# A change to a kernel

A Trainium2 kernel in raw Bass. Each change is traced through the code before it is run; then its result is given, and at the end why.

## The inputs

The reference program's inputs, by name, type and shape:

~~~text
x: float32 [1250, 1024]
src: int32 [40000]
dst: int32 [40000]
L0_gnn_W: float32 [1024, 1024]
L0_gnn_b: float32 [1024]
L0_ffn_Wm: float32 [1024, 1024]
L0_ffn_bm: float32 [1024]
L0_ffn_expert_emb: float32 [128, 16]
L0_ffn_W1: float32 [16, 128, 64]
L0_ffn_b1: float32 [16, 64]
L0_ffn_W2: float32 [16, 64, 128]
L0_ffn_b2: float32 [16, 128]
L0_ffn_Wo: float32 [1024, 1024]
L0_ffn_bo: float32 [1024]
L1_gnn_W: float32 [1024, 1024]
L1_gnn_a: float32 [1, 2048]
L1_ffn_router_w: float32 [1024, 8]
L1_ffn_w1: float32 [1024, 512]
L1_ffn_b1: float32 [512]
L1_ffn_w2: float32 [512, 1024]
L1_ffn_b2: float32 [1024]
L2_gnn_W: float32 [1024, 1024]
L2_gnn_b: float32 [1024]
L2_ffn_W_in: float32 [1024, 512]
L2_ffn_b_in: float32 [512]
L2_ffn_W_out: float32 [512, 1024]
L2_ffn_b_out: float32 [1024]
L3_gnn_rms_w: float32 [1024]
L3_gnn_W_down: float32 [1024, 256]
L3_gnn_Wl: float32 [256, 256]
L3_gnn_Wr: float32 [256, 256]
L3_gnn_att: float32 [4, 64]
L3_gnn_W_up: float32 [256, 1024]
L3_ffn_sg_w: float32 [256, 1024]
L3_ffn_su_w: float32 [256, 1024]
L3_ffn_sd_w: float32 [1024, 256]
L3_ffn_router_w: float32 [8, 1024]
L3_ffn_routing_bias: float32 [8]
L3_ffn_wg: float32 [8, 256, 1024]
L3_ffn_wu: float32 [8, 256, 1024]
L3_ffn_wd: float32 [8, 1024, 256]
~~~

## The kernel

This version passes the check below. Parts that the changes do not touch are left out, as marked.

~~~python
from contextlib import ExitStack
import concourse.bass as bass
from concourse import mybir
F32 = mybir.dt.float32
F16 = mybir.dt.float16
BF16 = mybir.dt.bfloat16
U16 = mybir.dt.uint16
I32 = mybir.dt.int32
ALU = mybir.AluOpType
ACT = mybir.ActivationFunctionType
AX_X = mybir.AxisListType.X
RMAX = bass.bass_isa.ReduceOp.max
P = 128
# ... lines 14 to 16 left out
DIM = 1024
E3 = 8
HID = 256
EDGES = 40000
T = -(-NODES // P)
NP = T * P
K = DIM // P
# ... lines 24 to 27 left out
NC = ET // CHUNK
HALF = 512
# ... lines 30 to 34 left out
R = 32
WINS = NP // R + 2
SPAN = EDGES // NC
U = 8
AWAY = 1.0e38
TILES = 30
def ds(i, n=1):
    return bass.ds(i, n)
# ... lines 43 to 46 left out
def pairs(e, n, body, first=2, last=0):
# ... lines 48 to 55 left out
def singles(e, n, body, first=1, last=0):
# ... lines 57 to 63 left out
def program(nc, A, out):
# ... lines 65 to 71 left out
    with ctx:
        def sb(name, shape, dt):
            return ctx.enter_context(nc.sbuf_tensor(name, shape, dt))
        def sem(name):
            return ctx.enter_context(nc.semaphore(name))
        def view(region, start, shape, dt):
            n = 1
            for s in shape:
                n *= s
            words = -(-n * SIZE[dt] // 4)
            ap = region[:, start // 4:start // 4 + words]
            if dt is not F32:
                ap = ap.bitcast(dt)[:, 0:n]
            if len(shape) == 2:
                ap = ap.rearrange("p (a b) -> p a b", a=shape[0])
# ... lines 87 to 95 stand in the diff
        work = sb("work", [P, NP], F32)
        bias = sb("bias", [P, NP], F32)
        cols = sb("cols", [P, 3 * K + 4], F32)
        xT_h = view(turned, 0, [K, NP], F16)
        xT_l = view(turned, K * NP * 2, [K, NP], BF16)
        h_h = view(hidden, 0, [T, DIM], F16)
        h_l = view(hidden, T * DIM * 2, [T, DIM], BF16)
        w_h = view(weights, 0, [K, DIM], F16)
        w_l = view(weights, K * DIM * 2, [K, DIM], BF16)
# ... lines 105 to 124 left out
        at = 2 * K * N3 * 4
# ... lines 126 to 157 left out
        visit_f = view(work, 1088, [3], F32)
        visit_i = view(work, 1104, [3], I32)
# ... lines 160 to 182 left out
        deg3 = small([T, 3], F32)
        deg_in = small([T], F32)
# ... lines 185 to 240 left out
        adj_words = adj_u16.bitcast(F32)
# ... lines 242 to 249 left out
        def area(which, shape, dt):
            base, begin, end = region[which]
            n = 1
            for s in shape:
                n *= s
            region[which] = (base, begin + -(-n * SIZE[dt] // 4) * 4, end)
            assert region[which][1] <= end
            return view(base, begin, shape, dt)
# ... lines 258 to 287 left out
        side = [area("weights", [4], F32) for _ in range(U)]
        row_now = [area("weights", [1], F32) for _ in range(U)]
        least_now = [area("weights", [1], F32) for _ in range(U)]
        least_two = [area("weights", [2], F32) for _ in range(U)]
        least_in = [area("weights", [1], F32) for _ in range(2)]
        drop = [area("weights", [2], F32) for _ in range(U)]
        decay = [area("weights", [2], F32) for _ in range(U)]
        least_sides = area("weights", [2], F32)
        residue = area("adj", [2], F32)
        residue_i = area("adj", [1], I32)
# ... lines 298 to 308 stand in the diff
        rows_f = hidden[:, :].rearrange("p (t n) -> p t n", t=T)
        slots_f = [view(hidden, b * 4096, [DIM], F32) for b in range(2)]
        slots_h = [v.bitcast(F16)[:, 0:DIM] for v in slots_f]
        slots_l = [v.bitcast(BF16)[:, DIM:2 * DIM] for v in slots_f]
        slotT_h = [view(hidden, 8192 + b * 4096, [K, P], F16) for b in range(2)]
        slotT_l = [view(hidden, 10240 + b * 4096, [K, P], BF16) for b in range(2)]
        y_now = [view(hidden, 16384 + b * 4096, [DIM], F32) for b in range(2)]
# ... lines 316 to 330 left out
        before = area("bias", [P], F16)
# ... lines 332 to 334 left out
        place_i = area("bias", [2 * T], I32)
        tiles_f = area("bias", [8], F32)
        tiles_i = area("bias", [2, 8], I32)
        tiles_end = area("bias", [8], F32)
        slots_before = area("bias", [8], F32)
# ... lines 340 to 346 stand in the diff
        route_bias = late([8], F32)
        bank = ctx.enter_context(nc.psum_tensor("bank", [P, 8, HALF], F32))
# ... lines 349 to 356 left out
        s_hits = sem("edge_bounds_step")
        s_hot = sem("onehots_made")
# ... lines 359 to 366 stand in the diff
        s_out_free = sem("product_free")
        s_hh = sem("high_part_kept")
# ... lines 369 to 372 left out
        s_rstd = sem("rstd_done")
        s_xhat = sem("xhat_done")
# ... lines 375 to 381 stand in the diff
        s_row = sem("row_split")
        s_cnt = sem("outs_counted")
# ... lines 384 to 431 left out
        s_aux = sem("layer3_constants")
        s_lr = sem("xl_xr_kept")
# ... lines 434 to 440 stand in the diff
        s_init = sem("states_begun")
        s_in = [sem(f"visit{b}_loaded") for b in range(U)]
# ... lines 443 to 464 left out
        s_gu = sem("gate_up_ready")
# ... lines 466 to 469 left out
        s_slots = [sem(f"slots{b}_loaded") for b in range(2)]
# ... lines 471 to 480 left out
        s_ylo = sem("first_rows_gathered")
        s_yhi = [sem(f"second_rows{b}_gathered") for b in range(4)]
        s_add = sem("rows_added")
        s_met = sem("waits_met")
        s_store = sem("x_stored")
        LOADS = [
# ... lines 487 to 511 left out
        SPLIT = n - sum(l[4] * max(1, l[5] // HALF) for l in LOADS if isinstance(l[3], str))
        def load_weights(e, store, first, end):
# ... lines 514 to 516 left out
            if store:
                wait(e, s_w, n)
            for name, dram, high, low, blocks, columns, free in LOADS[begin:names.index(end) if end else None]:
# ... lines 520 to 522 left out
                src = dram.rearrange("(k p) n -> p k n", p=P)
# ... lines 524 to 526 left out
                def body(h, name=name, n=n, skipped=skipped, high=high, low=low, src=src, width=width, per=per):
                    for b in range(2):
                        k, c = (h, b * width) if per == 2 else (h * 2 + b, 0)
                        m = n + h * 2 + b
                        part = (slice(None), ds(k, 1), slice(c, c + width))
                        flat = stage[:, b, 0:width]
                        if store:
                            e.wait_ge(s_stage[b], (h + n // 2 + 1) * 16)
                        if store and isinstance(low, str) and low == "max":
                            e.tensor_reduce(high[:, h * 2 + b:h * 2 + b + 1], flat, AX_X, ALU.max,
                                            apply_absolute_value=True).then_inc(s_w, 1)
                        elif store and isinstance(low, str):
                            q = h * 6 + b * 3 + (0 if low == "row" else 3 * K)
                            scale = w_row if low == "row" else w_quant[:, ds(F // P + k)].broadcast_to([P, width])
                            e.tensor_tensor(flat, flat, scale, ALU.mult).then_inc(s_wq, 1)
                            e.wait_ge(s_wq, q + 1)
                            e.tensor_tensor(flat, flat, magic[:, 0:1].broadcast_to([P, width]), ALU.add).then_inc(s_wq, 1)
                            e.wait_ge(s_wq, q + 2)
                            e.tensor_tensor(high[part], flat, magic[:, 0:1].broadcast_to([P, width]), ALU.subtract).then_inc(s_wq, 1)
                            e.wait_ge(s_wq, q + 3)
                            e.sem_inc(s_w, 1)
                        elif store:
                            if name == "L3_gnn_W_down":
                                e.tensor_tensor(flat, flat, cols[:, k:k + 1].broadcast_to([P, width]), ALU.mult).then_inc(s_rms, 1)
                                e.wait_ge(s_rms, k + 1)
                            e.tensor_copy(high[part], flat).then_inc(s_wh, 1)
                            e.wait_ge(s_wh, h * 2 + (b + 1 + skipped))
                            e.tensor_tensor(low[part], flat, high[part], ALU.subtract).then_inc(s_w, 1)
                        else:
                            wait(e, s_w, m - 1)
                            e.dma_start(flat, src[part]).then_inc(s_stage[b], 16)
                steps = blocks * per // 2
                singles(e, steps, body, first=steps if name in ("maxima_in", "maxima_out", "L2_ffn_W_out", "L3_gnn_W_down") else 1)
                n += blocks * per
        def wait_own(e, what, value):
            wait(e, what, value)
            if not isinstance(value, int):
                e.wait_ge(s_const, 1)
        def window_bounds(e, w):
            return (e.value_load(bounds[0:1, ds(w)], min_val=0, max_val=NC - 1),
                    e.value_load(bounds[0:1, ds(w + T)], min_val=1, max_val=NC))
# ... lines 568 to 616 stand in the diff
                body((0, 0), j, lambda back: back <= j)
            with e.Fori(0, middle) as h:
                for j in range(2):
# ... lines 620 to 625 left out
        def tile(i, j, back=0, each=1, more=0):
            return i[0] * (2 * each) + ((i[1] * 2 + j - back) * each + more)
# ... lines 628 to 647 left out
        def _(sp):
            sp.dma_start(edge_i[0:EP, 0, :], A["src"]).then_inc(s_edges, 16)
# ... lines 650 to 663 left out
            sp.dma_start(xr_table[NP:WINS * R, :], leaky[0][0:2 * R, 0, 0:HID]).then_inc(s_table, 16)
# ... lines 665 to 674 left out
            def load_visit(i, j, live):
# ... lines 676 to 682 left out
                sp.dma_start(idx_got[j][0:EP, :], A["src"][:, ds(column * CHUNK, CHUNK)]).then_inc(s_in[j], 16)
# ... lines 684 to 686 left out
                done = sp.snap((k + 65 - times) >> 6)
                sp.reg_mov(chunk, c + done)
                sp.reg_mov(again, (k + 1) * (1 - done))
            visits(sp, load_visit, 0)
            for h in range(4):
                for a in range(2):
                    if not h and not a:
                        sp.wait_ge(s_norm, 1)
# ... lines 695 to 706 stand in the diff
                sp.dma_start(out[ds(i * P, P), :], x[:, ds(i), :].rearrange("p a n -> p (a n)")).then_inc(s_store, 16)
            sp.wait_ge(s_add, 3 * T)
# ... lines 709 to 711 left out
        def _(pool):
# ... lines 713 to 733 left out
            count(src_row, [[1, NP]])
# ... lines 735 to 739 left out
            pool.tensor_copy(identb[:, :], ident[:, :])
            pool.tensor_copy(ident16[:, :], ident[:, :]).then_inc(s_const, 1)
# ... lines 742 to 748 stand in the diff
            pool.partition_all_reduce(low2_all[:, :], low2[:, :], P, RMAX).then_inc(s_mins, 1)
            load_weights(pool, True, "L1_ffn_w1", "maxima_in")
# ... lines 751 to 768 left out
            count(tile_no, [[1, TILES]]).then_inc(s_pool, 1)
# ... lines 770 to 779 left out
            def gather(i, j, live):
                pool.wait_ge(s_in[j], uses(i))
                pool.sem_inc(s_met, 1)
                for q in range(CHUNK):
                    pool.indirect_dma_start(xl_got[j][0:EP, q, :], None, xl_table[:, :],
                                            bass.IndirectOffsetOnAxis(ap=idx_got[j][0:EP, q:q + 1], axis=0),
                                            bounds_check=NP - 1).then_inc(s_got[j], 16)
# ... lines 787 to 801 stand in the diff
            for i in range(T):
                pool.indirect_dma_start(y_lo[i], None, slot_table[:, :], bass.IndirectOffsetOnAxis(ap=place_i[:, i:i + 1], axis=0),
                                        bounds_check=TILES * P - 1).then_inc(s_ylo, 16)
            middle = pool.value_load(meta[0:1, TILES + 8:TILES + 9], min_val=8, max_val=TILES // 2 - 3)
            pool.wait_ge(s_ys, middle * 32 + 64)
            pool.sem_inc(s_met, 1)
            for i in range(T):
                if i >= 4:
                    pool.wait_ge(s_add, T + 2 * (i - 4) + 2)
                pool.indirect_dma_start(y_hi[i], None, slot_table[:, :], bass.IndirectOffsetOnAxis(ap=place_i[:, T + i:T + i + 1], axis=0),
                                        bounds_check=TILES * P - 1).then_inc(s_yhi[i % 4], 16)
        @block.scalar
        def _(act):
# ... lines 815 to 829 left out
            def project_scaled(i, j, idx, scale):
                wait_own(act, s_out, idx * T + i + 1)
                act.activation(h_h[:, ds(i), :], ps_out[j], ACT.Copy, scale=scale[:, ds(i)]).then_inc(s_hh, 1)
            for name, at, n in (("L0_ffn_bm", 0, K), ("L0_ffn_b1", K, K), ("L1_ffn_b1", 2 * K, F // P),
                                ("L2_ffn_b_in", 2 * K + F // P, F // P)):
                act.dma_start(cols[:, at:at + n], A[name]).then_inc(s_cols, 16)
            wait_own(act, s_const, 1)
            act.dma_start(number_table, numbers).then_inc(s_visits_out, 16)
# ... lines 838 to 847 stand in the diff
            def norm_project(i, j, more=True):
                if more:
# ... lines 850 to 852 left out
            pairs(act, T - 2, norm_project, first=0)
# ... lines 854 to 884 left out
            wait_own(act, s_out, 2 * T)
# ... lines 886 to 897 left out
            act.activation(gT[0], bank[:, 0:3, :].rearrange("p a b -> p (a b)")[:, 0:NP], ACT.Copy).then_inc(s_gate, 1)
            def experts(hp, first=False):
                for jj in range(6):
# ... lines 901 to 909 left out
                    def high(j):
# ... lines 911 to 938 left out
            def project1(i, j):
                wait_own(act, s_out, i + (3 * T + 1))
# ... lines 941 to 951 left out
            def coef1_high(i, j):
                wait_own(act, s_cz, i + 1)
                if not isinstance(i, int) or i >= 2:
                    wait_own(act, s_out, i + (4 * T - 1))
# ... lines 956 to 1000 left out
            def coef2_high(i, j):
                if not isinstance(i, int) or i >= 2:
                    wait_own(act, s_out, i + (7 * T - 1))
# ... lines 1004 to 1018 left out
            act.sem_inc(s_turn_h, T)
# ... lines 1020 to 1049 left out
            def project3(i, j):
                wait_own(act, s_out, i + (9 * T + 1))
                act.activation(lr[:, ds(i), :], ps_out[j][:, 0:HALF], ACT.Copy).then_inc(s_lr, 1)
                act.activation(tab_h[:, ds(i)], ps_out[j][:, 0:HALF].rearrange("p (a s n) -> p a s n", a=1, s=2), ACT.Copy).then_inc(s_tabh, 1)
# ... lines 1054 to 1086 left out
            def out3(i, j):
# ... lines 1088 to 1090 left out
                act.activation(row_hi[:, ds(i), :], xhat[:, :].unsqueeze(1), ACT.Copy).then_inc(s_rowh, 1)
# ... lines 1092 to 1095 left out
            for unit3 in range(U3):
                f, c = unit3 // 3, unit3 % 3
                a, n = THIRD[c]
                act.wait_ge(s_gu, unit3 + 1)
# ... lines 1100 to 1108 left out
            def move(i, j, live):
# ... lines 1110 to 1113 left out
                if live(1):
                    wait_own(act, s_y, tile(i, j, 1, 1, 1))
                    wait_own(act, s_ys, tile(i, j, 1, 16, -16))
                    act.activation(y_now[b][:, 0:HALF], bank[:, 4 + 2 * b, :], ACT.Copy).then_inc(s_yh, 1)
# ... lines 1118 to 1133 left out
        def _(dve):
            step = [0]
            def link(ins):
                step[0] += 1
                ins.then_inc(s_v, 1)
                dve.wait_ge(s_v, step[0])
# ... lines 1140 to 1159 left out
            dve.sem_inc(s_hits, 1)
            done = dve.alloc_register("onehots")
            dve.reg_mov(done, 0)
            with dve.Fori(0, T) as w:
                first, end = window_bounds(dve, w)
                with dve.Fori(first, end) as c:
                    m = dve.snap(done)
                    for b in range(CHUNK):
                        dve.wait_ge(s_hot_free, m + (b + 1))
                        dve.tensor_scalar(src_hot[b][0:EP, :], src_row[0:EP, :], edge_f[0:EP, 0, ds(c * CHUNK + b)], None, ALU.is_equal)
                        dve.tensor_scalar(dst_hot[b][0:EP, :], dst_row[0:EP, :], edge_f[0:EP, 1, ds(c * CHUNK + b)],
                                          win_neg[0:EP, ds(w)], ALU.subtract, ALU.is_equal).then_inc(s_hot, 1)
                    dve.reg_add(done, done, CHUNK)
            dve.wait_ge(s_visits_out, 32)
            dve.tensor_copy(dst16[0:NC, :], span_i[0:NC, :])
            dve.tensor_reduce(visit_f[0:NC, 0:1], span_f[0:NC, :], AX_X, ALU.min)
            dve.tensor_copy(visit_f[0:NC, 2:3], chunk_no[0:NC, :])
            link(dve.tensor_reduce(spans[0:NC, 0:1], span_f[0:NC, :], AX_X, ALU.max))
            link(dve.tensor_tensor(spans[0:NC, 1:2], spans[0:NC, 0:1], visit_f[0:NC, 0:1], ALU.subtract))
            link(dve.tensor_copy(spans_i[0:NC, 0:1], spans[0:NC, 1:2]))
# ... lines 1180 to 1192 stand in the diff
            dve.tensor_copy(low_blocks[:, :], span[:, 1:2]).then_inc(s_most, 1)
            dve.wait_ge(s_sq, 1)
            dve.reciprocal(dinv_in[:, :], dinv_in[:, :]).then_inc(s_dinv, 1)
            def stats(i, base, updated):
# ... lines 1197 to 1199 left out
                dve.bn_stats(bn[:, 0, :], x[:, ds(i), 0:HALF].rearrange("p a n -> p (a n)"))
                dve.bn_stats(bn[:, 1, :], x[:, ds(i), HALF:DIM].rearrange("p a n -> p (a n)")).then_inc(s_bn, 1)
# ... lines 1202 to 1204 left out
            def normalise(i, base):
# ... lines 1206 to 1209 left out
                dve.tensor_scalar(xhat[:, :], x[:, ds(i), :], mv[:, 0:1], rstd[:, :], ALU.subtract, ALU.mult).then_inc(s_xhat, 1)
            def keep_turned_low(i, base):
                dve.wait_ge(s_turn_h, base + i + 1)
                dve.tensor_tensor(xT_l[:, :, ds(i * P, P)], ps_turn, xT_h[:, :, ds(i * P, P)], ALU.subtract).then_inc(s_turn, 1)
# ... lines 1214 to 1218 left out
            def norm_project(i, j, more=True):
# ... lines 1220 to 1224 left out
                dve.scalar_tensor_tensor(h_l[:, ds(i), :], ps_out[j], dinv_in[:, ds(i)], h_h[:, ds(i), :],
                                         ALU.mult, ALU.subtract).then_inc(s_out_free, 1)
# ... lines 1227 to 1229 left out
            def row_low(w):
                dve.wait_ge(s_row_h, w + 1)
                dve.tensor_tensor(row_l, adj[:, ds(w), :], row_h, ALU.subtract).then_inc(s_row, 1)
# ... lines 1233 to 1235 left out
            def count_out(w, j):
# ... lines 1237 to 1239 left out
                dve.tensor_reduce(deg_part[:, 1, :], coef_l[j], AX_X, ALU.add).then_inc(s_cnt, 1)
# ... lines 1241 to 1253 left out
            def gather0(i, j, more=True):
# ... lines 1255 to 1259 left out
                dve.wait_ge(s_out, i + (T + 1))
# ... lines 1261 to 1269 left out
            def up0(f):
                for c, (a, n) in enumerate(THIRD):
                    dve.wait_ge(s_up_h, f * 3 + (c + 1))
                    dve.scalar_tensor_tensor(hT_l[:, ds(f), a:a + n], bank[:, c, 0:n], cols[:, ds(f)], hT_h[:, ds(f), a:a + n],
                                             ALU.add, ALU.subtract).then_inc(s_up_free, 1)
# ... lines 1275 to 1278 left out
            dve.tensor_tensor(emb[1], emb_f, emb[0], ALU.subtract).then_inc(s_emb, 1)
            dve.tensor_tensor(b2[1], b2_f, b2[0], ALU.subtract).then_inc(s_emb, 1)
# ... lines 1281 to 1301 left out
            dve.tensor_tensor(lg, raw, spread(g_m, lg), ALU.subtract).then_inc(s_lg, 1)
# ... lines 1303 to 1315 left out
            dve.tensor_tensor(gT[1], bank[:, 0:3, :].rearrange("p a b -> p (a b)")[:, 0:NP], gT[0], ALU.subtract).then_inc(s_gate, 1)
# ... lines 1317 to 1321 left out
            def comb_low(s, b, c, head):
                a, n = THIRD[c]
                dve.wait_ge(s_comb_h, s + 1)
                dve.tensor_tensor(hT_l[:, ds(head), a:a + n], bank[:, 6 + b, 0:n], hT_h[:, ds(head), a:a + n], ALU.subtract).then_inc(s_comb, 1)
            def experts(hp, first=False, last=False):
                for jj in range(6):
                    s, b, c = hp * 6 + jj, jj % 2, jj % 3
                    a, n = THIRD[c]
                    for j in range(K + 1):
# ... lines 1331 to 1335 left out
                        if j > 0:
                            dve.wait_ge(s_hid_h, u)
                            dve.tensor_tensor(hid[b][1][:, j - 1, 0:n], unit[(jj * K + j - 1) % 3][:, 0:n], hid[b][0][:, j - 1, 0:n],
                                              ALU.subtract).then_inc(s_hid, 1)
# ... lines 1340 to 1352 left out
            def out0(i, j):
                keep_before(i, 2 * T)
                dve.wait_ge(s_out, i + (2 * T + 1))
# ... lines 1356 to 1548 left out
            for f in range(2):
                for c, (a, n) in enumerate(THIRD):
                    dve.wait_ge(s_up_h, 3 * K + 3 * F // P + f * 3 + c + 1)
                    dve.tensor_tensor(xdT[1][:, f, a:a + n], bank[:, c, 0:n], xdT[0][:, f, a:a + n], ALU.subtract).then_inc(s_up_free, 1)
# ... lines 1553 to 1558 left out
            dve.sem_inc(s_blocks, 1)
# ... lines 1560 to 1562 left out
            for i in range(0, T, 2):
                two = slice(i, i + 2)
                dve.wait_ge(s_tabh, i + 2)
                dve.tensor_tensor(tab_l[:, two], lr[:, two, :].rearrange("p t (s n) -> p t s n", s=2), tab_h[:, two], ALU.subtract).then_inc(s_tab, 2)
# ... lines 1567 to 1591 left out
            def prepare(i, j):
                dve.wait_ge(s_in[j], uses(i))
                dve.sem_inc(s_met, 1)
                first = dve.value_load(first_got[j][0:1, 0:1], min_val=0, max_val=NP)
# ... lines 1596 to 1602 left out
            def update_state(i, j, back):
# ... lines 1604 to 1609 left out
                dve.tensor_tensor(added[v % 2], weighed[v].unsqueeze(1).broadcast_to([P, 2, HID // 4 + 1]),
                                  side[v][:, 2:4].unsqueeze(2).broadcast_to([P, 2, HID // 4 + 1]), ALU.mult).then_inc(s_state, 1)
# ... lines 1612 to 1616 left out
            def visit_minima(i, j, back):
# ... lines 1618 to 1621 left out
                dve.sem_inc(s_met, 1)
# ... lines 1623 to 1625 left out
                dve.scalar_tensor_tensor(least_two[v], side[v][:, 0:2], least_in[v % 2], least[:, ds(w, 2)], ALU.add, ALU.min).then_inc(s_least, 1)
                dve.wait_ge(s_least, count(i, j, back, 4, 2))
                dve.tensor_tensor(drop[v], least_two[v], least[:, ds(w, 2)], ALU.subtract).then_inc(s_least, 1)
                dve.tensor_tensor_reduce(least_sides, least_two[v], side[v][:, 0:2], 1.0, BIG, ALU.add, ALU.min, least_now[v]).then_inc(s_least, 1)
                dve.wait_ge(s_least, count(i, j, back, 4, 3))
                dve.tensor_scalar(least[:, ds(w, 2)], least_two[v], 0.0, None, ALU.add).then_inc(s_now, 1)
            def attend(i, j, live):
# ... lines 1633 to 1641 left out
                if live(2):
                    dve.wait_ge(s_pth, visit(i, j, 1))
                    dve.tensor_tensor(pT_l[j % 2][0:EP], bank[0:EP, 6, :], pT_h[j % 2][0:EP], ALU.subtract).then_inc(s_ptl, 1)
# ... lines 1645 to 1652 left out
            dve.tensor_tensor(aggT[1], bank[:, 0:5, :].rearrange("p a b -> p (a b)").rearrange("p (a b) -> p a b", a=2), aggT[0], ALU.subtract).then_inc(s_aggt, 1)
            dve.wait_ge(s_small, 16 * (K + 4))
            link(dve.tensor_copy(q_w[0], q_f))
            dve.tensor_tensor(q_w[1], q_f, q_w[0], ALU.subtract).then_inc(s_router1, 1)
# ... lines 1657 to 1659 left out
            def out3(i, j):
# ... lines 1661 to 1663 left out
                dve.wait_ge(s_out, i + (10 * T + 1))
# ... lines 1665 to 1671 left out
            dve.tensor_tensor(q_l, raw3, route_bias.unsqueeze(1).broadcast_to([P, T, 8]), ALU.add).then_inc(s_lg, 1)
# ... lines 1673 to 1701 left out
            link(dve.tensor_tensor(q_l, bank[:, 3, 0:T * 8].rearrange("p (t e) -> p t e", e=8), slots_before.unsqueeze(1).broadcast_to([P, T, 8]), ALU.add))
            dve.tensor_tensor(q_lo, q_lo, q_l, ALU.mult)
            link(dve.tensor_tensor(q_hi, q_hi, q_l, ALU.mult))
            dve.tensor_reduce(place[:, 0:T], q_lo, AX_X, ALU.add)
            link(dve.tensor_reduce(place[:, T:2 * T], q_hi, AX_X, ALU.add))
            dve.tensor_copy(place_i, place).then_inc(s_route, 1)
            link(dve.tensor_tensor(passed[0:1], tile_no[0:1].unsqueeze(2).broadcast_to([1, TILES, 8]),
# ... lines 1709 to 1714 stand in the diff
            link(dve.tensor_copy(meta[0:1, TILES + 9:TILES + 10], meta_f[0:1, 0:1]))
            link(dve.tensor_scalar(meta[0:1, TILES + 8:TILES + 9], meta[0:1, TILES + 9:TILES + 10], 1, None, ALU.logical_shift_right))
            dve.sem_inc(s_route, 1)
            for unit3 in range(U3):
# ... lines 1719 to 1723 left out
                dve.tensor_tensor(h_all[1][:, f, a:a + n], up_buf[c][:, 0:n], h_all[0][:, f, a:a + n], ALU.subtract).then_inc(s_h3l, 1)
# ... lines 1725 to 1727 left out
            def move(i, j, live):
                b = (j - 1) % 2
                if live(0):
                    dve.wait_ge(s_silu, tile(i, j, 0, 1, U3 + 1))
                    dve.tensor_tensor(gated[j], gated[j], bank[:, 2 + j, HID:2 * HID], ALU.mult).then_inc(s_th, 1)
                if live(1):
                    wait(dve, s_ys, tile(i, j, 1, 16, -16))
                    dve.wait_ge(s_y, tile(i, j, 1, 1, 1))
                    dve.tensor_copy(y_now[b][:, HALF:DIM], bank[:, 5 + 2 * b, :]).then_inc(s_yl, 1)
                if live(0):
                    dve.wait_ge(s_h3h, tile(i, j, 0, 1, U3 + 1))
                    dve.tensor_tensor(gatedT[j][1], bank[:, 2 + j, 0:2 * P].rearrange("p (f n) -> p f n", f=2), gatedT[j][0], ALU.subtract).then_inc(s_th, 1)
# ... lines 1740 to 1747 left out
            for i in range(T):
                dve.wait_ge(s_out, 11 * T + i + 1)
# ... lines 1750 to 1755 left out
        def _(pe):
            pe.wait_ge(s_const, 1)
            pe.sem_inc(s_hot_free, CHUNK)
            done = pe.alloc_register("onehots")
            pe.reg_mov(done, 0)
            pe.wait_ge(s_hits, 3)
            with pe.Fori(0, T) as w:
                first, end = window_bounds(pe, w)
# ... lines 1764 to 1790 left out
            def tile_row(j, lhs, rhs, blocks, between=None, late=None, terms=((0, 0), (1, 0), (0, 1))):
# ... lines 1792 to 1798 left out
                product(*right, blocks // 2, blocks, blocks, terms).then_inc(s_out, 1)
# ... lines 1800 to 1805 left out
            def project_two(parts):
                for k in range(K):
                    pe.wait_ge(s_w, parts - 2 * (K - 1 - k))
                    for i in range(2):
# ... lines 1810 to 1813 left out
                        if k == K - 1:
                            mm.then_inc(s_out, 1)
            turn(0, 0)
            def norm_project(i, j, more=True):
                if isinstance(i, int) and i == 0:
                    pe.wait_ge(s_w, PARTS["L0_gnn_W"])
# ... lines 1820 to 1827 left out
            def turn_row(w, low):
# ... lines 1829 to 1834 left out
                row, dt, idt = (row_l, BF16, identb) if low else (row_h, F16, ident16)
# ... lines 1836 to 1842 left out
            def gathered_counts(i, j, n_low, between, late):
                for half in range(2):
                    to, at = bank[:, 2 * j + half, :], slice(half * HALF, (half + 1) * HALF)
# ... lines 1846 to 1858 left out
                last.then_inc(s_out, 1)
# ... lines 1860 to 1864 left out
            def gather0(i, j, more=True):
                if isinstance(i, int) and i < 2:
# ... lines 1867 to 1870 left out
                def late():
                    if more:
# ... lines 1873 to 1879 stand in the diff
            gather0(T - 1, 1, False)
            turn(T - 1, T)
            def up_unit(f, c, base, lhs, rhs, blocks, terms=((0, 0), (1, 0), (0, 1))):
                a, n = THIRD[c]
                if isinstance(f, int) and f == 0:
# ... lines 1885 to 1891 left out
            pe.wait_ge(s_w, PARTS["L0_ffn_Wm"])
# ... lines 1893 to 1915 left out
            pe.wait_ge(s_w, PARTS["L0_ffn_W2"])
# ... lines 1917 to 1942 left out
            pe.wait_ge(s_w, PARTS["L0_ffn_Wo"])
# ... lines 1944 to 1984 left out
            pe.wait_ge(s_w, PARTS["L1_ffn_w1"])
# ... lines 1986 to 1996 left out
            pe.wait_ge(s_w, PARTS["L1_ffn_w2"])
# ... lines 1998 to 2027 left out
            pe.wait_ge(s_w, PARTS["L2_ffn_W_in"])
# ... lines 2029 to 2042 left out
            pe.wait_ge(s_w, PARTS["L2_ffn_W_out"])
            pe.wait_ge(s_up_free, 3 * K + 6 * F // P)
            for k in range(F // P):
                pe.wait_ge(s_hq_l, k + 1)
                for i in range(2):
# ... lines 2048 to 2051 left out
                    if k == F // P - 1:
                        mm.then_inc(s_out, 1)
# ... lines 2054 to 2063 left out
            pe.wait_ge(s_w, PARTS["L3_gnn_W_down"])
# ... lines 2065 to 2069 left out
            pe.wait_ge(s_w, PARTS["L3_gnn_Wr"])
            pe.wait_ge(s_up_free, 3 * K + 6 * F // P + 6)
            def project3(i, j):
                if not isinstance(i, int) or i >= 2:
                    pe.wait_ge(s_tabh, i - 1)
                product(ps_out[j][:, 0:HALF], lambda k, a: xdT[a][:, k, ds(i * P, P)], lambda k, b: wlr[b][:, k, :], 0, 2, 2).then_inc(s_out, 1)
# ... lines 2076 to 2119 left out
            for k in range(2):
                for t in range(T):
                    at = k * T + t
                    last = pe.transpose(bank[:, at // 4, (at % 4) * P:(at % 4 + 1) * P], sums[:, t, k * P:(k + 1) * P], ident[:, :])
            last.then_inc(s_aggt, 1)
            pe.wait_ge(s_w, PARTS["L3_gnn_W_up"])
# ... lines 2126 to 2142 left out
            pe.wait_ge(s_w, GU0 + K)
            pe.wait_ge(s_upd, 7 * T)
            def gate_up(unit3):
# ... lines 2146 to 2154 left out
                mm.then_inc(s_gu, 1)
# ... lines 2156 to 2161 left out
            for t in range(1, T):
                mm = pe.matmul(bank[:, 3, t * 8:T * 8], ones16, chosen[:, 0:(T - t) * 8], start=False, stop=t == T - 1)
            mm.then_inc(s_route, 1)
# ... lines 2165 to 2171 stand in the diff
                pe.wait_ge(s_slots[j], (i[0] + (i[1] - back // 2 + 1)) * 16)
                for k in range(K):
                    pe.transpose(bank[:, 0, :].bitcast(F16)[:, k * P:(k + 1) * P], slots_h[j][:, k * P:(k + 1) * P], ident16[:, :])
                    last = pe.transpose(bank[:, 1, :].bitcast(BF16)[:, k * P:(k + 1) * P], slots_l[j][:, k * P:(k + 1) * P], identb[:, :])
                last.then_inc(s_st, 1)
# ... lines 2177 to 2184 stand in the diff
                    pe.wait_ge(s_w, e3 * 12 + (EX0 + 12))
                    product(bank[:, 2 + j, :], lambda k, p: (slotT_h, slotT_l)[p][j][:, k, :],
# ... lines 2187 to 2193 stand in the diff
                    for half in range(2):
                        mm = product(bank[:, 4 + 2 * b + half, :], lambda k, p: gatedT[b][p][:, k, :],
                                     lambda k, p: (dn_h, dn_l)[p][:, ds(side3), k, half * HALF:(half + 1) * HALF].rearrange("p a n -> p (a n)"), 0, 2, 2)
# ... lines 2197 to 2207 left out
            pe.wait_ge(s_w, EX0 + 12 * E3 + 4)
            pe.wait_ge(s_h3l, U3)
# ... lines 2210 to 2254 left out
~~~

## The check

Each version is built for the chip and then run in the instruction-level simulator with its race detector on. The run must end, and the outputs must be finite and agree with the reference within bounds. A version can fail by a data race, a semaphore race, a deadlock, NaN or inf, wrong values, a read of memory that it has not written, or a refusal by the build. The simulator fills memory that was never written with NaN and refuses most reads of bytes that still belong to an earlier tile.

## Change 1, to the kernel above

~~~diff
--- before.py
+++ after.py
@@ -87,9 +87,10 @@
             return ap
         x = sb("x", [P, T, DIM], F32)
         adj = sb("adj", [P, T, NP], U16)
-        turned = sb("turned", [P, K * NP], F32)
+        both = sb("weights_and_turned", [P, K * DIM + K * NP], F32)
+        weights = both[:, 0:K * DIM]
+        turned = both[:, K * DIM:K * DIM + K * NP]
         hidden = sb("hidden", [P, T * DIM], F32)
-        weights = sb("weights", [P, K * DIM], F32)
         stage = sb("stage", [P, 2, HALF], F32)
         coef = sb("coef", [P, 2 * NP], F32)
         xhat = sb("xhat", [P, DIM], F32)
@@ -298,11 +299,12 @@
         inverse = area("adj", [NP // R], F32)
         blocks_i = area("adj", [2], I32)
         att = bias[:, 0:HID]
-        gu_h = weights[:, :].bitcast(F16).rearrange("p (s q k n) -> p s q k n", s=2, q=2, k=K)[:, :, 0]
-        gu_l = weights[:, :].bitcast(BF16).rearrange("p (s q k n) -> p s q k n", s=2, q=2, k=K)[:, :, 1]
-        dn_h = adj_words[:, 0:4096].bitcast(F16).rearrange("p (s q k n) -> p s q k n", s=2, q=2, k=2)[:, :, 0]
-        dn_l = adj_words[:, 0:4096].bitcast(BF16).rearrange("p (s q k n) -> p s q k n", s=2, q=2, k=2)[:, :, 1]
-        dn_all = (view(adj_words, 16384, [2, DIM], F16), view(adj_words, 20480, [2, DIM], BF16))
+        gu_h = both[:, 0:3 * K * HALF].bitcast(F16).rearrange("p (s q k n) -> p s q k n", s=3, q=2, k=K)[:, :, 0]
+        gu_l = both[:, 0:3 * K * HALF].bitcast(BF16).rearrange("p (s q k n) -> p s q k n", s=3, q=2, k=K)[:, :, 1]
+        dn_h = adj_words[:, 0:6 * DIM].bitcast(F16).rearrange("p (s q k n) -> p s q k n", s=3, q=2, k=2)[:, :, 0]
+        dn_l = adj_words[:, 0:6 * DIM].bitcast(BF16).rearrange("p (s q k n) -> p s q k n", s=3, q=2, k=2)[:, :, 1]
+        dn_all = (view(hidden, 32768, [2, DIM], F16), view(hidden, 36864, [2, DIM], BF16))
+        parts = [stage[:, 0, :], stage[:, 1, :], view(turned, 16384, [HALF], F32), view(turned, 18432, [HALF], F32)]
         h_all = (view(coef, 0, [2, NP], F16), view(coef, 5120, [2, NP], BF16))
         row_hi = hidden[:, :].bitcast(F16).rearrange("p (t n) -> p t n", t=T)[:, :, 0:DIM]
         row_lo = hidden[:, :].bitcast(BF16).rearrange("p (t n) -> p t n", t=T)[:, :, DIM:2 * DIM]
@@ -340,7 +342,8 @@
         tile_no = area("bias", [TILES], F32)
         tile_expert = area("bias", [TILES], F32)
         meta_f = area("bias", [2], F32)
-        meta = area("bias", [TILES + 12], I32)
+        meta = area("bias", [2 * TILES + 12], I32)
+        tile_set = area("top", [2, TILES], F32)
         passed = area("top", [TILES, 8], F16)
         upto_sum = area("top", [8, 8], F32)
         gate2 = late([2, T], F32)
@@ -359,8 +362,7 @@
         s_hot_free = sem("onehots_free")
         s_adj = sem("adj_window_summed")
         s_adj_free = sem("adj_window_stored")
-        s_deg = sem("degrees_known")
-        s_most = sem("degree_bound_step")
+        s_most = sem("visits_and_degrees_step")
         s_sq = sem("degree_roots")
         s_dinv = sem("degree_factors")
         s_out = sem("product_ready")
@@ -375,7 +377,7 @@
         s_turned = sem("tile_turned")
         s_turn_h = sem("turned_high_kept")
         s_turn = sem("turned_split")
-        s_stage = [sem(f"stage{b}_loaded") for b in range(2)]
+        s_stage = [sem(f"stage{b}_loaded") for b in range(4)]
         s_wh = sem("weight_high_kept")
         s_w = sem("weight_split")
         s_row_h = sem("row_high_kept")
@@ -434,7 +436,6 @@
         s_tabh = sem("table_high_kept")
         s_tab = sem("table_split")
         s_table = sem("tables_stored")
-        s_visits = sem("visits_known")
         s_visits_out = sem("visits_stored")
         s_visits_in = sem("visits_loaded")
         s_blocks = sem("visit_blocks_known")
@@ -568,49 +569,46 @@
         U3 = 6
         GU0 = PARTS["L3_gnn_W_up"]
         EX0 = GU0 + K
-        def load_part(e, store, h, at, src, row, c, high, low):
-            b = at % 2
-            flat = stage[:, b, :]
+        def load_part(e, store, at, src, row, c, high, low):
+            later = at - (EX0 + 12)
+            b = later % 4 if later >= 0 else at % 2
+            nth = at // 2 if later < 0 else later // 4 + ((EX0 + 12) // 2 if b < 2 else 0)
             if store:
-                e.wait_ge(s_stage[b], h * (12 * 16) + (at // 2 + 1) * 16)
-                e.sem_inc(s_met, 1)
-                e.tensor_copy(high, flat).then_inc(s_wh, 1)
-                e.wait_ge(s_wh, h * 24 + (at + 1 - GU0 + SPLIT))
-                e.tensor_tensor(low, flat, high, ALU.subtract).then_inc(s_w, 1)
+                e.wait_ge(s_stage[b], (nth + 1) * 16)
+                e.tensor_copy(high, parts[b]).then_inc(s_wh, 1)
+                e.wait_ge(s_wh, at + 1 - GU0 + SPLIT)
+                e.tensor_tensor(low, parts[b], high, ALU.subtract).then_inc(s_w, 1)
             else:
-                e.wait_ge(s_w, h * 24 + (at - 1))
-                e.dma_start(flat, src[:, row, c:c + HALF]).then_inc(s_stage[b], 16)
+                if later in (2, 3):
+                    e.wait_ge(s_gu, U3)
+                else:
+                    e.wait_ge(s_w, at - (1 if later < 2 else 3))
+                e.dma_start(parts[b], src[:, row, c:c + HALF]).then_inc(s_stage[b], 16)
         gu_src = A["L3_gu"].rearrange("(k p) n -> p k n", p=P)
         dn_src = A["L3_down"].rearrange("(k p) n -> p k n", p=P)
         def load_shared(e, store):
             for k in range(K):
-                load_part(e, store, 0, GU0 + k, gu_src, ds(E3 * K + k), 0, gu_h[:, 1, k, :].unsqueeze(1), gu_l[:, 1, k, :].unsqueeze(1))
+                load_part(e, store, GU0 + k, gu_src, E3 * K + k, 0, gu_h[:, 1, k, :], gu_l[:, 1, k, :])
         def load_shared_down(e, store):
             for part in range(4):
                 k, c = part // 2, part % 2 * HALF
-                load_part(e, store, 0, EX0 + 12 * E3 + part, dn_src, ds(E3 * 2 + k), c, dn_all[0][:, k:k + 1, c:c + HALF], dn_all[1][:, k:k + 1, c:c + HALF])
-        def load_expert(e, store, h, j):
-            first = isinstance(h, int)
-            if store and not first:
-                done = e.value_load(meta[0:1, ds(h * 2 + (TILES + j - 2))], min_val=1, max_val=TILES)
+                load_part(e, store, EX0 + 12 * E3 + part, dn_src, E3 * 2 + k, c, dn_all[0][:, k, c:c + HALF], dn_all[1][:, k, c:c + HALF])
+        def load_expert(e, store, n, first=0, end=12):
+            side = n % 3
+            if store and first == 0 and n >= 3:
+                done = e.value_load(meta[0:1, TILES + n - 3:TILES + n - 2], min_val=1, max_val=TILES)
                 e.wait_ge(s_tgu, done)
                 e.sem_inc(s_met, 1)
-            elif store and j:
-                e.wait_ge(s_gu, U3)
-            elif store:
-                e.wait_ge(s_out, 11 * T)
-            for k in range(K):
-                load_part(e, store, h, EX0 + 12 * j + k, gu_src, ds(h * (2 * K) + (j * K + k)), 0, gu_h[:, j, k, :].unsqueeze(1), gu_l[:, j, k, :].unsqueeze(1))
-            if store and not first:
+            elif store and first == 0:
+                e.wait_ge(*((s_gu, U3) if n else (s_out, 11 * T)))
+            for part in range(first, min(end, K)):
+                load_part(e, store, EX0 + 12 * n + part, gu_src, n * K + part, 0, gu_h[:, side, part, :], gu_l[:, side, part, :])
+            if store and end > K and n >= 3:
                 e.wait_ge(s_y, done)
                 e.sem_inc(s_met, 1)
-            for part in range(4):
+            for part in range(max(first - K, 0), end - K):
                 k, c = part // 2, part % 2 * HALF
-                load_part(e, store, h, EX0 + 12 * j + K + part, dn_src, ds(h * 4 + (j * 2 + k)), c, dn_h[:, j, k:k + 1, c:c + HALF], dn_l[:, j, k:k + 1, c:c + HALF])
-        def load_experts(e, store):
-            with e.Fori(1, E3 // 2) as h:
-                for j in range(2):
-                    load_expert(e, store, h, j)
+                load_part(e, store, EX0 + 12 * n + K + part, dn_src, n * 2 + k, c, dn_h[:, side, k, c:c + HALF], dn_l[:, side, k, c:c + HALF])
         def tiles(e, body, drain):
             middle = e.value_load(meta[0:1, TILES + 8:TILES + 9], min_val=8, max_val=TILES // 2 - 3)
             for j in range(2):
@@ -695,12 +693,14 @@
                     sp.dma_start(sums[a * R:(a + 1) * R, :, h * (HID // 4):(h + 1) * (HID // 4)],
                                  state[h * R:(h + 1) * R, a:a + 4 * (T - 1) + 1:4, 0:HID // 4]).then_inc(s_sums, 16)
             load_shared(sp, False)
-            load_expert(sp, False, 0, 0)
+            load_expert(sp, False, 0)
+            load_expert(sp, False, 1, 0, 2)
             sp.wait_ge(s_placed, 2 * T * 16)
             for b in range(2):
                 sp.dma_start(slots_f[b], slot_table[b * P:(b + 1) * P, :]).then_inc(s_slots[b], 16)
-            load_expert(sp, False, 0, 1)
-            load_experts(sp, False)
+            load_expert(sp, False, 1, 2)
+            for n in range(2, E3):
+                load_expert(sp, False, n)
             load_shared_down(sp, False)
             with sp.Fori(0, T - 1) as i:
                 sp.wait_ge(s_add, i * 2 + (T + 2))
@@ -742,7 +742,7 @@
             pool.wait_ge(s_hits, 1)
             pool.partition_all_reduce(hit_all[0:NC, :], hit[0:NC, :], NC, RMAX).then_inc(s_hits, 1)
             load_weights(pool, True, "L0_gnn_W", "L0_ffn_Wm")
-            pool.wait_ge(s_most, 1)
+            pool.wait_ge(s_most, 3)
             pool.partition_all_reduce(hit_all[:, 0:1], span[:, 0:1], P, RMAX).then_inc(s_most, 1)
             load_weights(pool, True, "L0_ffn_Wm", "L1_ffn_w1")
             pool.wait_ge(s_mins, 1)
@@ -787,15 +787,16 @@
             visits(pool, gather, 0)
             pool.wait_ge(s_sums, 16 * 16)
             load_shared(pool, True)
-            load_expert(pool, True, 0, 0)
+            load_expert(pool, True, 0)
             pool.wait_ge(s_route, 3)
             for k in range(2):
                 for t in range(T):
                     pool.indirect_dma_start(slot_table[:, :], bass.IndirectOffsetOnAxis(ap=place_i[:, k * T + t:k * T + t + 1], axis=0),
                                             rows_f[:, t, :], None, bounds_check=TILES * P - 1).then_inc(s_placed, 16)
-            load_expert(pool, True, 0, 1)
-            load_experts(pool, True)
+            for n in range(1, E3):
+                load_expert(pool, True, n)
             load_shared_down(pool, True)
+            pool.wait_ge(s_w, EX0 + 12 * E3 + 4)
             done = pool.value_load(meta[0:1, TILES + 6:TILES + 7], min_val=1, max_val=TILES)
             pool.wait_ge(s_ys, done * 16)
             pool.sem_inc(s_met, 1)
@@ -838,10 +839,10 @@
             act.dma_start(slot_table.rearrange("(n p) d -> p n d", p=P), xhat[:, :].unsqueeze(1).broadcast_to([P, TILES, DIM])).then_inc(s_visits_out, 16)
             act.sem_inc(s_adj_free, 1)
             singles(act, T, store_window, first=0)
-            wait_own(act, s_visits, 1)
+            wait_own(act, s_most, 1)
             act.dma_start(dst_table, dst16[0:NC, :]).then_inc(s_visits_out, 16)
             act.dma_start(visit_table, visit_i[0:NC + U, :]).then_inc(s_visits_out, 16)
-            wait_own(act, s_deg, 1)
+            wait_own(act, s_most, 2)
             act.activation(dinv_in[:, :], deg_in[:, :], ACT.Sqrt, bias=ones[:, 0:1]).then_inc(s_sq, 1)
             std_of(0, 0)
             keep_turned_high(0, 0)
@@ -1180,13 +1181,13 @@
             link(dve.tensor_scalar(spans_i[0:NC, 1:2], spans_i[0:NC, 0:1], 5, None, ALU.logical_shift_right))
             link(dve.tensor_copy(spans[0:NC, 2:3], spans_i[0:NC, 1:2]))
             link(dve.tensor_scalar(visit_f[0:NC, 1:2], spans[0:NC, 2:3], 1.0, None, ALU.add))
-            dve.tensor_copy(visit_i[0:NC + U, :], visit_f[0:NC + U, :]).then_inc(s_visits, 1)
+            dve.tensor_copy(visit_i[0:NC + U, :], visit_f[0:NC + U, :]).then_inc(s_most, 1)
             dve.wait_ge(s_adj_free, T + 1)
-            dve.tensor_reduce(deg_in[:, :], deg3[:, :, :], AX_X, ALU.add).then_inc(s_deg, 1)
+            dve.tensor_reduce(deg_in[:, :], deg3[:, :, :], AX_X, ALU.add).then_inc(s_most, 1)
             link(dve.memset(deg_out[:, :], 1.0))
-            dve.wait_ge(s_deg, 1)
+            dve.wait_ge(s_most, 2)
             dve.tensor_reduce(span[:, 0:1], deg_in[:, :], AX_X, ALU.max).then_inc(s_most, 1)
-            dve.wait_ge(s_most, 2)
+            dve.wait_ge(s_most, 4)
             link(dve.tensor_scalar(span[:, 1:2], hit_all[:, 0:1], -2048.0, 0.0, ALU.add, ALU.max))
             link(dve.tensor_scalar(span[:, 1:2], span[:, 1:2], float(T), float(T - 1), ALU.mult, ALU.min))
             link(dve.tensor_scalar(span[:, 1:2], span[:, 1:2], 1.0, None, ALU.add))
@@ -1709,6 +1710,11 @@
                                    tiles_end[0:1].unsqueeze(1).broadcast_to([1, TILES, 8]), ALU.is_ge))
             link(dve.tensor_reduce(tile_expert[0:1], passed[0:1], AX_X, ALU.add))
             link(dve.tensor_scalar(tile_expert[0:1], tile_expert[0:1], float(E3 - 1), None, ALU.min))
+            dve.tensor_scalar(tile_set[0:1, 0, :], tile_expert[0:1], 3.0, -3.0, ALU.is_ge, ALU.mult)
+            link(dve.tensor_scalar(tile_set[0:1, 1, :], tile_expert[0:1], 6.0, -3.0, ALU.is_ge, ALU.mult))
+            link(dve.tensor_tensor(tile_set[0:1, 0, :], tile_set[0:1, 0, :], tile_set[0:1, 1, :], ALU.add))
+            link(dve.tensor_tensor(tile_set[0:1, 1, :], tile_set[0:1, 0, :], tile_expert[0:1], ALU.add))
+            dve.tensor_copy(meta[0:1, TILES + 12:2 * TILES + 12], tile_set[0:1, 1, :])
             dve.tensor_copy(meta[0:1, 0:TILES], tile_expert[0:1])
             dve.tensor_copy(meta[0:1, TILES:TILES + 8], tiles_end[0:1])
             link(dve.tensor_scalar(meta_f[0:1, 0:1], tiles_end[0:1, 7:8], -3.0, None, ALU.add))
@@ -1873,7 +1879,7 @@
                         turn_row(i + 1, True)
                     turn_before(i, T)
                 gathered_counts(i, j, n_low, (lambda: turn_row(i + 1, False)) if more else None, late)
-            pe.wait_ge(s_most, 3)
+            pe.wait_ge(s_most, 5)
             n_low = pe.value_load(low_blocks[0:1, 0:1], min_val=1, max_val=T)
             pairs(pe, T - 2, gather0)
             gather0(T - 2, 0)
@@ -2165,7 +2171,7 @@
             for unit3 in range(1, U3):
                 gate_up(unit3)
             pe.wait_ge(s_route, 4)
-            parity = [pe.alloc_register(f"parity{j}") for j in range(2)]
+            which_set = [pe.alloc_register(f"which_set{j}") for j in range(2)]
             def turn_slots(i, j, back):
                 wait(pe, s_sth, tile(i, j, back))
                 wait(pe, s_stl, tile(i, j, back))
@@ -2177,8 +2183,8 @@
             def expert(i, j, live):
                 if live(0):
                     e3 = pe.value_load(meta[0:1, ds(tile(i, j))], min_val=0, max_val=E3 - 1)
-                    pe.reg_mov(parity[j], e3 & 1)
-                    side3 = pe.snap(parity[j], min_val=0, max_val=1)
+                    pe.reg_mov(which_set[j], pe.value_load(meta[0:1, ds(tile(i, j, 0, 1, TILES + 12))], min_val=0, max_val=2))
+                    side3 = pe.snap(which_set[j], min_val=0, max_val=2)
                     pe.wait_ge(s_sth, tile(i, j, 0, 1, 1))
                     pe.wait_ge(s_stl, tile(i, j, 0, 1, 1))
                     wait(pe, s_th, tile(i, j, 2, 2, 2))
@@ -2187,7 +2193,7 @@
                             lambda k, p: (gu_h, gu_l)[p][:, ds(side3), k, :].rearrange("p a n -> p (a n)"), 0, K, K).then_inc(s_tgu, 1)
                 if live(1):
                     b = (j - 1) % 2
-                    side3 = pe.snap(parity[b], min_val=0, max_val=1)
+                    side3 = pe.snap(which_set[b], min_val=0, max_val=2)
                     pe.wait_ge(s_th, tile(i, j, 1, 2, 2))
                     wait(pe, s_yh, tile(i, j, 3, 1, 1))
                     wait(pe, s_yl, tile(i, j, 3, 1, 1))
~~~

### Trace

1. Hunks in order.
   - `weights` and `turned` become slices of one tensor `both`.
   - `gu_h/gu_l` and `dn_h/dn_l` go from 2 to 3 sides. `dn_all` moves from `adj` to `hidden`. `parts` adds two staging buffers in `turned`.
   - `meta` gains TILES words, and `tile_set` is new in "top".
   - `s_deg` and `s_visits` fold into `s_most`, and `s_stage` goes from 2 to 4.
   - `load_part` and `load_expert` are rewritten, and the runtime loop becomes a Python loop.
   - The SP and Pool call orders change, and Pool gets a wait on `s_w` before the `y_lo` gathers.
   - The `s_most` values are renumbered on Pool, Act, DVE and PE.
   - DVE computes `tile_set`, and PE uses `which_set` in place of parity.

2. Shapes. The layout fits T = 10 and NP = 1280. `both` has 8192 + 10240 = 18432 words, the same total as before. `gu` takes 3*8*512 = 12288 words, or 24576 halves = 3*2*8*512. Side 2 is words 8192 to 12287, that is `turned` bytes 0 to 16383. `parts[2]` and `parts[3]` are `turned` bytes 16384 to 20479, just behind it. `dn` takes 6144 words = 12288 halves = 3*2*2*1024, ending at byte 24576, where the old `dn_all` ended. The new `dn_all` ends at 40960, exactly the end of `hidden`. `load_part` now uses integer rows, so both sides of each copy are [P, 512]. The shapes agree.

3. `s_most`. The increments are the `visit_i` copy (1), `deg_in` (2), the span maximum (3), Pool's reduce (4) and `low_blocks` (5). Act waits for 1 and 2, DVE for 2 before the maximum and 4 before `hit_all`, Pool for 3, PE for 5. Could a wait be met by another increment? The first three come from DVE in queue order, a strict FIFO by the Trainium skill's TensorE page. Pool's comes only after 3, and DVE's last only after 4. The value sequence is unique. Two semaphores are removed and two added, so the number is unchanged.

4. Staging counts. Up to expert 0, `b = at % 2` and `nth = at // 2`. For later = 0, which is `at = EX0+12`, b = 0 and nth = (EX0+12)//2. With EX0 even, as the old two-buffer numbering across `h * (12*16)` also used it, that equals the number of earlier loads on each of the two semaphores. For later = 2, b = 2 and nth = 0, so the wait is 16 on a fresh semaphore. For later = 4, b = 0 and nth is one more. The last four parts, later = 84 to 87, follow the same rule. Each semaphore has one DMA in flight, as these waits, each for a single DMA's step of 16, require.

5. Staging reuse. SP waits for `s_w >= at-1` when later < 2, so part at-2, the previous user of that buffer, is split. From later = 4 it waits for `at-3`, so part at-4 is split. Buffers 2 and 3 have no previous part but cover `xT_h`, so later 2 and 3 wait for `s_gu >= U3`, the last gate/up product. TensorE matmuls complete in program order by the Trainium skill. SP keeps its order, so nothing later jumps that wait.

6. Could the new SP order deadlock? `load_expert(sp, False, 1, 0, 2)` takes parts 0 and 1; its down range is range(0, -6), empty. Part 1 waits for s_w = EX0+12, met when Pool finishes expert 0. Pool then waits for `s_route` 3, scatters and enters expert 1, without needing the slots that SP loads next. `load_expert(sp, False, 1, 2)` yields gate parts 2 to 7 and down parts 0 to 3. All 12 parts are issued once.

7. Side reuse on Pool. Expert 1 overwrites the shared `gu` on side 1 after `s_gu` U3. Expert 2 overwrites `turned` after the same wait. Expert 3 waits for `s_tgu >= tiles_end[0]`, then for `s_y` before its down parts; expert 7 waits for expert 4's end. Three sides give one more expert of slack: PE's first tile of expert 3 needs `s_y` for expert 0's last tile, which is produced one trip behind. It is produced in the trip of the next tile, belonging to expert 1 or 2 if either has tiles. The old two-set form needed even more.

8. Does Pool read `meta` before it is written? Its first such `value_load` is for expert 3, after the `s_gu` U3 wait. DVE writes `meta` before its U3 loop over the gate/up results. The waits of `gate_up` are left out, but the old code made its first `meta` load after the same wait, and the new one comes later still.

9. `tile_set`. Experts 0 to 2 get offset 0, 3 to 5 get -3, 6 and 7 get -6. Adding the expert gives 0,1,2,0,1,2,0,1, equal to `n % 3`. The first `tensor_scalar` has no link, but the linked one behind it on the same queue completes later, and the sum follows. The copy into `meta[TILES+12:]` follows a link and is covered by later links before `sem_inc(s_route, 1)`. PE reads after `s_route` 4. The highest index, 29 + 42 = 71, is inside 2*30+12 = 72. A separate register per j holds the set until the down product of the next trip, as parity did.

10. The `y_lo` gathers. Its views are left out. The added `pool.wait_ge(s_w, EX0 + 12 * E3 + 4)` would cover the case that it lies over `turned`, where `parts` are read until the last split. Side 2 also lies there, used by experts 2 and 5. `done` is `meta[TILES+6]`, the end of expert 6, so stores through expert 6 are finished and with them PE's reads of side 2. Expert 7 is on side 1, outside `turned`. That closes.

11. `dn_all` in `hidden` bytes 32768 to 40959. The rows there are scattered to `slot_table`; SP waits for `s_placed` = 2*T*16 before loading expert 1's part 2, and Pool writes `dn_all` only after all experts. The printed slots, `slotT` and `y_now` end at 24576. The place of `y_hi` and some tile buffers is left out, so an overlap cannot be shown. Likewise the second use of `adj` bytes 16384 to 24575, now from expert 2, meets no printed live view.

12. The removed `sem_inc(s_met, 1)` in `load_part` stood behind waits that are now constants. No printed wait reads `s_met`. The remaining register waits in `load_expert` keep theirs.

13. Weighing. The riskiest new access is the gather or stage traffic in `turned` beside side 2; the `s_gu` U3, `done` and final `s_w` waits close it. What remains is unseen aliasing in `hidden`, `adj` and "top". The forecast is a pass.

Verdict before the run: it passes the check (chance of passing: 75 in 100).

### Result

The version passed the check. It also gave the right result on a Trainium2 chip.

## Why change 1 passed

A near version failed with a data race:

~~~text
RaceCondition: Single-core race (core 0)
WRITE(weights_and_turned) without proper synchronization with prior op READ(weights_and_turned) which is Pool instruction #914, but this WRITE is only synchronized with Pool instructions through #913. The current op is SDMA packets on SWDGE queue 0 (qPoolDynamic) engines 0,1,2,3,4,5,6,7,8,9,10,11,12,13,14,15 (#344 on engine 0).
Prior Instruction I-4856 :  PL TensorTensor wait:S[weight_high_kept]>=230 out=[dt.bfloat16@hidden_set+19968:[[20480, 128], [1, 512]]] in=[dt.float32@weights_and_turned_set+12800:[[18432, 128], [1, 512]], dt.float16@hidden_set+17920:[[20480, 128], [1, 512]]] op=AluOpType.subtract  update:S[weight_split]++1
[cut]
~~~

From that version to this one:

~~~diff
--- before.py
+++ after.py
@@ -797,4 +797,5 @@
                 load_expert(pool, True, n)
             load_shared_down(pool, True)
+            pool.wait_ge(s_w, EX0 + 12 * E3 + 4)
             done = pool.value_load(meta[0:1, TILES + 6:TILES + 7], min_val=1, max_val=TILES)
             pool.wait_ge(s_ys, done * 16)
~~~

The weakest place is the new staging in `turned`. `load_shared_down` makes its last `low` subtract from `parts[3]`: part 3 has `later` 87, and 87 % 4 = 3. `parts[3]` is `view(turned, 18432, ...)`, which is word 8192 + 4608 = 12800 of `both`. The message names exactly that: a Pool TensorTensor reading `weights_and_turned_set+12800`, with `wait:S[weight_high_kept]>=230` and `update:S[weight_split]++1`.

The racing write runs on `qPoolDynamic`. It is likely a `y_lo` gather, whose views are left out. The wait on `s_wh` had covered the preceding copy (synchronised "through #913"), but nothing on Pool waited for #914 before the DMA; the printed wait for that value of `s_w` is PE's. The `s_ys` wait covers PE's products and the stores, not Pool's last split.

`pool.wait_ge(s_w, EX0 + 12 * E3 + 4)` waits for that increment. The last part has `at` = EX0 + 99, so its increment brings `s_w` to EX0 + 100, the value awaited.

The deciding rule comes from the message and the GPSIMD page: queue order on Pool is not completion, so a later conflicting access needs a wait that covers the producer, or an explicit drain. Before the change all parts were staged in `stage`, outside `turned`, so this read did not exist there. The near version on a chip: not run.

The trace in hindsight. The forecast was right. Step 10 decided it: it tied the added `s_w` wait to the last split's reads of `parts` in `turned`. It said only "would cover the case that it lies over `turned`", because the `y_lo` views are left out; the message now shows a Pool-queue DMA writing there. One slip, in step 1: "The SP and Pool call orders change". Only SP's order does; Pool still runs expert 0, the scatters, experts 1 to 7, then the shared down part. Steps 8 and 11 rested on left-out lines (`gate_up`'s waits, the place of `y_hi` and tile buffers). The passing runs, simulator and chip, showed no fault from those doubts.

To carry over. When staging buffers move into memory that a later Pool-issued DMA overwrites, check that Pool has a wait or an explicit drain that covers the last compute read of that staging, not only the copy before it or other engines' reads.
